# A change to a kernel

A Trainium2 kernel in raw Bass. Each change is traced through the code before it is run; then its result is given, and at the end why.

## The inputs

The reference program's inputs, by name, type and shape:

~~~text
x: float32 [64, 128, 128]
ctx_768: float32 [64, 77, 96]
mask_1x1xSxS2_bk0: bool [1, 1, 128, 77]
L0_xattn_ln_gamma: float32 [128]
L0_xattn_ln_beta: float32 [128]
L0_xattn_Wq: float32 [128, 1024]
L0_xattn_Wkv: float32 [96, 2048]
L0_xattn_Wo: float32 [1024, 128]
L0_xattn_bo: float32 [128]
L0_ffn_ln_gamma: float32 [128]
L0_ffn_ln_beta: float32 [128]
L0_ffn_fc1_q: int32 [128, 512]
L0_ffn_fc1_scales: float32 [1, 512]
L0_ffn_fc1_bias: float32 [512]
L0_ffn_fc2_q: int32 [512, 128]
L0_ffn_fc2_scales: float32 [4, 128]
L0_ffn_fc2_bias: float32 [128]
L1_xattn_Wq: float32 [128, 512]
L1_xattn_Wk: float32 [96, 512]
L1_xattn_Wv: float32 [96, 512]
L1_xattn_Wo: float32 [512, 128]
L1_xattn_bo: float32 [128]
L1_ffn_W1: float32 [512, 128]
L1_ffn_b1: float32 [512]
L1_ffn_W2: float32 [128, 512]
L1_ffn_b2: float32 [128]
L2_xattn_Wq: float32 [128, 1024]
L2_xattn_Wk: float32 [96, 1024]
L2_xattn_Wv: float32 [96, 1024]
L2_xattn_Wo: float32 [1024, 128]
L2_xattn_bo: float32 [128]
L2_ffn_gate_W: float32 [128, 8]
L2_ffn_W1: float32 [8, 128, 64]
L2_ffn_b1: float32 [8, 64]
L2_ffn_W2: float32 [8, 64, 128]
L2_ffn_b2: float32 [8, 128]
L2_ffn_Ws1: float32 [128, 64]
L2_ffn_bs1: float32 [64]
L2_ffn_Ws2: float32 [64, 128]
L2_ffn_bs2: float32 [128]
L2_ffn_route_scale: float32 []
L3_xattn_Wq: float32 [128, 128]
L3_xattn_bq: float32 [128]
L3_xattn_Wk: float32 [96, 128]
L3_xattn_bk: float32 [128]
L3_xattn_Wv: float32 [96, 128]
L3_xattn_bv: float32 [128]
L3_ffn_W1: float32 [8, 128, 512]
L3_ffn_b1: float32 [8, 512]
L3_ffn_W2: float32 [8, 512, 128]
L3_ffn_b2: float32 [8, 128]
L3_ffn_Wr: float32 [128, 8]
L3_ffn_br: float32 [8]
L3_ffn_gamma: float32 [128]
L3_ffn_beta: float32 [128]
~~~

## The kernel

This version passes the check below. Parts that the changes do not touch are left out, as marked.

~~~python
from contextlib import ExitStack
import numpy as np
import concourse.bass as bass
import concourse.mybir as mybir
F32 = mybir.dt.float32
F32R = mybir.dt.float32r
BF16 = mybir.dt.bfloat16
ALU = mybir.AluOpType
ACT = mybir.ActivationFunctionType
AX = mybir.AxisListType
ds = bass.ds
P = 128
BATCH = 64
KEYS = 77
CDIM = 96
HEAD = 64
GT = 4
GROUPS = BATCH // GT
GCOLS = GT * KEYS
EPS = 1e-5
MAGIC = 1.5 * 2.0 ** 23
BANK = 512
class Counter:
    def __init__(self, sem, credit=0):
        self.sem, self.credit, self.base = sem, credit, credit
    def claim(self, total):
        c = Claim(self.sem, self.base, self.credit, total)
        self.base += total
        return c
class Claim:
    def __init__(self, sem, base, credit, total):
        self.sem, self.base, self.credit, self.total = sem, base, credit, total
    def at(self, n):
        return n + self.base
    def free(self, n):
        return n + 1 + (self.base - self.credit)
def for_groups(eng, body, peel=1):
    with eng.Fori(0, GROUPS // 2 - peel) as i:
        body(2 * i, 0, 2 * peel)
        body(2 * i + 1, 1, 2 * peel)
    for left in range(2 * peel - 1, -1, -1):
        body(GROUPS - 1 - left, 1 - left % 2, left)
def three_passes(eng, out, lhs, rhs, start=True, stop=True):
    eng.matmul(out, lhs[0], rhs[0], start=start, stop=False)
    eng.matmul(out, lhs[0], rhs[1], start=False, stop=False)
    return eng.matmul(out, lhs[1], rhs[0], start=False, stop=stop)
def bc(ap, n):
    return ap.unsqueeze(2).broadcast_to([ap.shape[0], ap.shape[1], n])
class Core:
    def __init__(self, nc, ctx, ins, out):
        self.nc, self.ctx, self.ins, self.out = nc, ctx, ins, out
        self.x = self.sb(ctx, "x", [P, BATCH, P], F32)
        self.ident = self.sb(ctx, "ident", [P, P], F32)
        self.ident_bf = self.sb(ctx, "ident_bf", [P, P], BF16)
        self.neg_half = self.sb(ctx, "neg_half", [P, GT], F32)
        self.eps = self.sb(ctx, "eps", [P, GT], F32)
        self.stats = self.sb(ctx, "ln_stats", [P, GT, 6], F32)
        self.mean_var = self.sb(ctx, "ln_mean_var", [P, GT, 2], F32)
# ... lines 59 to 64 stand in the diff
        self.ps_t = ctx.enter_context(nc.psum_tensor("ps_t", [P, 2, BANK], F32))
        self.ps_o = ctx.enter_context(nc.psum_tensor("ps_o", [P, BANK], F32))
        self.counters = {}
        self.credits = []
    def sb(self, ctx, name, shape, dt):
        return ctx.enter_context(self.nc.sbuf_tensor(name, shape, dt))
    def bank(self, n):
        if n < 3:
            return self.ps_s[:, n, :]
        if n < 5:
            return self.ps_p[:, n - 3, :]
        return self.ps_t[:, n - 5, :] if n < 7 else self.ps_o[:, :]
    def claim(self, name, total, credit=0, owner=None):
        if name not in self.counters:
            sem = self.ctx.enter_context(self.nc.semaphore(name))
            self.counters[name] = Counter(sem, credit)
            if credit:
                self.credits.append((owner, sem, credit))
        return self.counters[name].claim(total)
    def grant(self, owner, eng):
        for who, sem, credit in self.credits:
            if who == owner:
                eng.sem_inc(sem, credit)
class Chain:
    def __init__(self, claim):
        self.claim, self.n = claim, 0
    def step(self, eng, ins):
        ins.then_inc(self.claim.sem, 1)
        self.n += 1
        eng.wait_ge(self.claim.sem, self.claim.at(self.n))
class LayerNorm:
    def __init__(self, core, twice=False, bias=None, dest=None, once=False):
        self.dest = dest or (lambda g, k: core.z[:, k, :])
        self.core, self.twice, self.bias = core, twice, bias
        self.stats_ready = core.claim("stats_ready", GT * GROUPS)
        self.stats_seen = core.claim("stats_seen", GROUPS)
        self.aggr_ready = core.claim("aggr_ready", GT * GROUPS)
        self.once = once
        self.pool_steps = 2 if not twice else 8 if once else 7
        if once:
            self.once_added = core.claim("once_added", GT * GROUPS)
        self.rstd_step = core.claim("rstd_step", self.pool_steps * GROUPS)
        self.z_ready = core.claim("z_ready", GT * GROUPS)
        self.bias_added = core.claim("bias_added", GROUPS) if bias is not None else None
    def vector_stats(self, eng, g):
        c = self.core
        for k in range(GT):
            eng.bn_stats(c.stats[:, k, :], c.x[:, ds(GT * g + k, 1), :].rearrange("p a d -> p (a d)"))\
               .then_inc(self.stats_ready.sem, 1)
        eng.wait_ge(self.stats_ready.sem, self.stats_ready.at(GT * g + GT))
# ... lines 115 to 121 stand in the diff
            ins.then_inc(self.rstd_step.sem, 1)
            n += 1
            eng.wait_ge(self.rstd_step.sem, self.rstd_step.at(self.pool_steps * g + n))
        eng.wait_ge(self.aggr_ready.sem, self.aggr_ready.at(GT * g + GT))
        step(eng.tensor_tensor(c.ln_var[:, :], c.mean_var[:, :, 1], c.eps[:, :], ALU.add))
        step(eng.tensor_tensor(c.rstd[:, :], c.ln_var[:, :], c.neg_half[:, :], ALU.pow))
        if self.twice:
            step(eng.tensor_tensor(c.ln_var[:, :], c.mean_var[:, :, 1], c.rstd[:, :], ALU.mult))
            step(eng.tensor_tensor(c.ln_var[:, :], c.ln_var[:, :], c.rstd[:, :], ALU.mult))
            step(eng.tensor_tensor(c.ln_var[:, :], c.ln_var[:, :], c.eps[:, :], ALU.add))
# ... lines 132 to 138 stand in the diff
        c = self.core
        eng.wait_ge(self.z_ready.sem, self.z_ready.at(GT * g + GT))
        xg = c.x[:, ds(GT * g, GT), :]
        eng.tensor_tensor(xg, xg, self.bias[:, :].unsqueeze(1).broadcast_to([P, GT, P]), ALU.add)\
           .then_inc(self.bias_added.sem, 1)
# ... lines 144 to 159 stand in the diff
    TILES = BATCH // PARTS
    def __init__(self, core, ctx, name):
        self.core = core
        self.stats = core.sb(ctx, name + "_stats", [P, BATCH, 6], F32)
        self.mv = core.sb(ctx, name + "_mean_var", [P, BATCH, 2], F32)
        self.rstd = core.sb(ctx, name + "_rstd", [P, BATCH], F32)
        self.stats_ready = core.claim("stats_ready", BATCH)
        self.stats_seen = core.claim("stats_seen", self.PARTS)
        self.aggr_ready = core.claim("aggr_ready", BATCH)
        self.std_ready = core.claim("std_ready", self.PARTS)
        self.rstd_ready = core.claim("rstd_step", self.PARTS)
    def mean_of(self, b):
        return self.mv[:, ds(b, 1), :].rearrange("p a s -> p (a s)")[:, 0:1]
    def rstd_of(self, b):
        return self.rstd[:, ds(b, 1)]
    def vector(self, eng):
        row = lambda t, b: t[:, ds(b, 1), :].rearrange("p a d -> p (a d)")
        def invert(q):
            part = self.rstd[:, self.TILES * q:self.TILES * (q + 1)]
            eng.wait_ge(self.std_ready.sem, self.std_ready.at(q + 1))
            eng.reciprocal(part, part).then_inc(self.rstd_ready.sem, 1)
        for q in range(self.PARTS):
            with eng.Fori(self.TILES // GT * q, self.TILES // GT * (q + 1)) as g:
                for k in range(GT):
                    eng.bn_stats(row(self.stats, GT * g + k), row(self.core.x, GT * g + k))\
                       .then_inc(self.stats_ready.sem, 1)
            eng.wait_ge(self.stats_ready.sem, self.stats_ready.at(self.TILES * (q + 1)))
            eng.sem_inc(self.stats_seen.sem, 1)
            for b in range(self.TILES * q, self.TILES * (q + 1)):
                eng.bn_aggr(self.mv[:, b, :], self.stats[:, b, :]).then_inc(self.aggr_ready.sem, 1)
            if q > 0:
                invert(q - 1)
        invert(self.PARTS - 1)
        self.wait(eng)
    def scalar(self, eng):
        for q in range(self.PARTS):
            part = slice(self.TILES * q, self.TILES * (q + 1))
            eng.wait_ge(self.aggr_ready.sem, self.aggr_ready.at(self.TILES * (q + 1)))
            eng.activation(self.rstd[:, part], self.mv[:, part, 1], ACT.Sqrt, bias=self.core.eps[:, 0:1])\
               .then_inc(self.std_ready.sem, 1)
    def wait(self, eng, part=PARTS - 1):
        eng.wait_ge(self.rstd_ready.sem, self.rstd_ready.at(part + 1))
class SavedLayerNorm(LayerNorm):
    def __init__(self, core, batch, bias=None, dest=None):
        self.core, self.batch, self.bias, self.once = core, batch, bias, False
        self.dest = dest or (lambda g, k: core.z[:, k, :])
        self.z_ready = core.claim("z_ready", GT * GROUPS)
        self.bias_added = core.claim("bias_added", GROUPS) if bias is not None else None
    def vector_stats(self, eng, g):
        pass
    def pool(self, eng, g):
        pass
    def vector_z(self, eng, g):
        for k in range(GT):
            b = GT * g + k
            eng.tensor_scalar(self.dest(g, k), self.core.x[:, ds(b, 1), :].rearrange("p a d -> p (a d)"),
                              self.batch.mean_of(b), self.batch.rstd_of(b), ALU.subtract, ALU.mult)\
               .then_inc(self.z_ready.sem, 1)
class Phase:
    def sync(self, eng):
        pass
    def gpsimd(self, eng):
        pass
    def scalar(self, eng):
        pass
    def vector(self, eng):
        pass
    def tensor(self, eng):
        pass
class Setup(Phase):
    PER = 6
    BANKS = -(-BATCH // PER)
    RING = 4
    def __init__(self, core):
        self.core = core
        ctx = core.ctx
        self.scope = ExitStack()
        core.ct_scope = ExitStack()
        ctx.callback(core.ct_scope.close)
        core.ct_hi = core.sb(core.ct_scope, "ct_hi", [CDIM, BATCH * KEYS], F32R)
        core.ct_lo = core.sb(core.ct_scope, "ct_lo", [CDIM, BATCH * KEYS], F32R)
# ... lines 241 to 269 left out
        eng.affine_select(out=c.ident[:, :], in_=c.ident[:, :], compare_op=ALU.not_equal, fill=1.0,
                          base=0, pattern=[[-1, P]], channel_multiplier=1)\
# ... lines 272 to 307 left out
class CrossAttention(Phase):
# ... lines 309 to 314 left out
    def __init__(self, core, name, heads, wq, wk, wv, wo, bo, before, twice=False,
                 gamma=None, beta=None, mask=None, setup=None):
        self.core, self.name, self.heads, self.before = core, name, heads, before
# ... lines 318 to 338 left out
        sb, ctx = core.sb, ExitStack()
# ... lines 340 to 382 left out
        self.ln = LayerNorm(core, twice, self.bias)
# ... lines 384 to 442 left out
        par, k = i // GT, i % GT
# ... lines 444 to 453 left out
        sem = self.w_loaded.sem
# ... lines 455 to 493 left out
        n, sem = P * self.full, self.val_in[t % 2].sem
# ... lines 495 to 534 left out
    def scores(self, eng, t, zt, keys, first=False):
# ... lines 536 to 554 left out
    def tensor(self, eng):
# ... lines 556 to 621 left out
        with eng.Fori(0, self.WINDOWS - 1) as w:
# ... lines 623 to 628 left out
    def copy_values(self, eng, u, bank, w, v):
        unit, n = v // 2, self.value_rows(v)
        slot, turn = unit % self.STAGES, unit // self.STAGES
        if v % 2 == 0 and not (isinstance(w, int) and w == 0 and turn == 0):
# ... lines 633 to 667 left out
    def scalar(self, eng):
# ... lines 669 to 712 left out
        with eng.Fori(0, self.WINDOWS - 1) as w:
            window(w, False)
        window(self.WINDOWS - 1, True)
    def shift(self, eng, t, par):
# ... lines 717 to 719 left out
        for b in range(self.NB):
            h0, nh = self.head_span(b)
            bank = by_head(c.ps_s[:, b, 0:nh * KEYS], nh)
            dest = by_head(self.e[:, par, h0 * KEYS:(h0 + nh) * KEYS], nh)
            source.append((h0, nh, dest if self.masked else bank, dest))
            eng.wait_ge(self.scores_ready.sem, self.scores_ready.at(self.NB * t + b + 1))
            if self.masked:
                eng.tensor_tensor(dest, bank, self.mask_add[:, :].unsqueeze(1).broadcast_to([P, nh, KEYS]),
# ... lines 728 to 734 left out
        for b, (h0, nh, src, dest) in enumerate(source):
            eng.wait_ge(self.max_ready.sem, self.max_ready.at(self.NB * t + b + 1))
            eng.tensor_tensor(dest, src, bc(self.mx[:, h0:h0 + nh], KEYS), ALU.subtract)\
# ... lines 738 to 758 left out
    def vector(self, eng):
# ... lines 760 to 788 left out
        self.ln.vector_z(eng, 0)
# ... lines 790 to 793 left out
        def body(g, par, left):
            last = left == 0
            for k in range(GT):
# ... lines 797 to 800 left out
                if not last and k == 1:
                    self.ln.vector_z(eng, g + 1)
# ... lines 803 to 809 left out
        for_groups(eng, body)
        eng.wait_ge(self.res_done.sem, self.res_done.at(BATCH))
        eng.sem_inc(self.done.sem, 1)
    def gpsimd(self, eng):
# ... lines 814 to 828 left out
        with eng.Fori(0, self.WINDOWS - 2) as w:
# ... lines 830 to 839 left out
class Hidden(Phase):
    RING = 4
    row_bias = False
    def setup(self, before, widths, func, ln, gated=False):
        core = self.core
        self.before, self.widths, self.func, self.gated = before, widths, func, gated
        self.C = len(widths)
        cl = core.claim
        self.ln = ln
# ... lines 849 to 859 left out
        sb = self.core.sb
# ... lines 861 to 873 left out
    def hidden(self, eng, g, par, first=False):
# ... lines 875 to 887 left out
    def output(self, eng, g, par, tiles=range(GT)):
# ... lines 889 to 891 left out
            self.add_bias(eng, par)
        for k in tiles:
            o = self.obank(par)[:, k * P:(k + 1) * P]
            for c in range(self.C):
                w = self.widths[c]
                mm = eng.matmul(o, self.hid[0:w, par, c, k * P:(k + 1) * P], self.w2[0:w, c, :],
                                start=c == 0 and not self.row_bias,
                                stop=c == self.C - 1 and not self.gated and (k == GT - 1 or not self.row_bias))
            if self.gated:
                mm = self.gated_bias(eng, g, par, k, o)
        if GT - 1 in tiles:
            mm.then_inc(self.out_done.sem, 1)
    def add_bias(self, eng, par):
        pass
    def turn_gates(self, eng, g, par, which):
        pass
    def tensor_walk(self, eng):
        self.turn_z(eng, 0, 0)
        self.hidden(eng, 0, 0, True)
        self.turn_gates(eng, 0, 0, range(5))
        self.turn_z(eng, 1, 1)
        def step(g, par, left):
            if left > 0:
                self.hidden(eng, g + 1, 1 - par)
                self.turn_gates(eng, g + 1, 1 - par, (0, 1))
            if left > 1:
                self.turn_z(eng, g + 2, par)
            self.output(eng, g, par, (0, 1))
            if left > 0:
                self.turn_gates(eng, g + 1, 1 - par, (2, 3))
            self.output(eng, g, par, (2, 3))
            if left > 0:
                self.turn_gates(eng, g + 1, 1 - par, (4,))
        for_groups(eng, step)
    def copy_zt(self, eng, g, par, first=False):
        if not first:
            eng.wait_ge(self.zt_split.sem, self.zt_split.at(g))
        eng.wait_ge(self.zt_turned.sem, self.zt_turned.at(g + 1))
        src = self.core.bank(5)
        if self.affine is not None:
            ins = eng.activation(self.zt[:, :], src, ACT.Identity, scale=self.affine[:, 0:1],
                                 bias=self.affine[:, 1:2])
        else:
            ins = eng.activation(self.zt[:, :], src, ACT.Copy)
        ins.then_inc(self.zt_copied.sem, 1)
    def activate(self, eng, g, par, first=False):
        eng.wait_ge(self.added.sem, self.added.free(g))
        for c in range(self.C):
            w = self.widths[c]
            eng.wait_ge(self.hid_done.sem, self.hid_done.at(self.C * g + c + 1))
            eng.activation(self.hid[0:w, par, c, :], self.hbank(c)[0:w, :], self.func,
                           bias=self.b1[0:w, c:c + 1]).then_inc(self.act_done.sem, 1)
    def scalar_walk(self, eng):
        self.copy_zt(eng, 0, 0, True)
        self.activate(eng, 0, 0, True)
        self.copy_zt(eng, 1, 1)
        def step(g, par, left):
            if left > 0:
                self.activate(eng, g + 1, 1 - par)
            if left > 1:
                self.copy_zt(eng, g + 2, par)
                self.stage_gates(eng, g + 2, par)
        for_groups(eng, step)
    def stage_gates(self, eng, g, par):
        pass
    def split_zt(self, eng, g, par):
        eng.wait_ge(self.zt_copied.sem, self.zt_copied.at(g + 1))
        hi, lo = (p[:, par, :] for p in self.zt_parts)
        eng.tensor_copy(hi, self.zt[:, :]).then_inc(self.zt_hi_done.sem, 1)
        eng.wait_ge(self.zt_hi_done.sem, self.zt_hi_done.at(g + 1))
        eng.tensor_tensor(lo, self.zt[:, :], hi.bitcast(F32), ALU.subtract).then_inc(self.zt_split.sem, 1)
    def apply_gates(self, eng, g, par, which=range(5)):
        pass
    def add_output(self, eng, g, par):
        c = self.core
        eng.wait_ge(self.out_done.sem, self.out_done.at(g + 1))
        if self.ln.bias_added is not None:
            eng.wait_ge(self.ln.bias_added.sem, self.ln.bias_added.at(g + 1))
        if self.ln.once:
            eng.wait_ge(self.ln.once_added.sem, self.ln.once_added.at(GT * g + GT))
# ... lines 972 to 992 stand in the diff
                self.apply_gates(eng, g + 1, 1 - par, (0, 1))
            if left > 1:
# ... lines 995 to 1000 stand in the diff
        eng.sem_inc(self.done.sem, 1)
    def gpsimd(self, eng):
        eng.wait_ge(self.before.sem, self.before.at(1))
        self.ln.pool(eng, 0)
        self.wait_bias(eng)
        self.ln.pool_bias(eng, 0)
        with eng.Fori(1, GROUPS) as g:
            self.ln.pool(eng, g)
            self.ln.pool_bias(eng, g)
class SiluFfn(Hidden):
    F = 512
    row_bias = True
    LOW = 32
    def __init__(self, core, before):
        self.core = core
        self.i = {k[len("L0_ffn_"):]: v for k, v in core.ins.items() if k.startswith("L0_ffn_")}
        C = self.F // P
        sb, ctx = core.sb, ExitStack()
        self.affine = sb(ctx, "f0_gb", [P, 2], F32)
        self.b1 = sb(ctx, "f0_b1", [P, C], F32)
        self.bias = sb(ctx, "f0_b2", [P, P], F32)
        self.q1 = sb(ctx, "f0_q1", [P, self.F], mybir.dt.int32)
        self.q2 = sb(ctx, "f0_q2", [P, C, P], mybir.dt.int32)
        self.s1 = sb(ctx, "f0_s1", [P, self.F], F32)
        self.w2 = self.s2 = sb(ctx, "f0_w2", [P, C, P], F32)
        self.w1 = [sb(ctx, f"f0_w1{h}", [P, self.F], F32R) for h in ("hi", "lo")]
        self.ones = sb(ctx, "f0_ones", [P, P], F32R)
        self.bias_rows = sb(ctx, "f0_bias_rows", [P, GT, P], F32R)
        self.setup(before, [P] * C, ACT.Silu, LayerNorm(core, True, None, once=True))
        self.buffers(ctx, "f0_")
        ctx.close()
        self.loaded = core.claim("w_loaded", 16 * 9)
        self.rows_clear = core.claim("rows_clear", 2)
        self.prep = core.claim("prep_step", 9)
    def sync(self, eng):
        i = self.i
        eng.wait_ge(self.before.sem, self.before.at(1))
        with self.core.nc.allow_non_contiguous_dma("small columns"):
            for dst, src in (
                    (self.q1[:, :], i["fc1_q"]), (self.s1[:, :], i["fc1_scales"][0].partition_broadcast(P)),
                    (self.q2[:, :, :], i["fc2_q"].rearrange("(c p) d -> p c d", p=P)),
                    (self.s2[:, :, :].rearrange("p c d -> p (c d)"),
                     i["fc2_scales"].rearrange("c d -> (c d)").partition_broadcast(P)),
                    (self.affine[:, 0:1], i["ln_gamma"].unsqueeze(1)),
                    (self.affine[:, 1:2], i["ln_beta"].unsqueeze(1)),
                    (self.b1[:, :], i["fc1_bias"].rearrange("(c p) -> p c", p=P))):
                eng.dma_start(dst, src).then_inc(self.loaded.sem, 16)
        eng.wait_ge(self.rows_clear.sem, self.rows_clear.at(1))
        for row in (0, self.LOW):
            eng.dma_start(self.bias[row:row + 1, :], i["fc2_bias"].unsqueeze(0)).then_inc(self.loaded.sem, 16)
    def gpsimd(self, eng):
# ... lines 1052 to 1059 stand in the diff
    def vector(self, eng):
        eng.wait_ge(self.before.sem, self.before.at(1))
        self.ln.vector_stats(eng, 0)
        eng.wait_ge(self.loaded.sem, self.loaded.at(16 * 9))
        p = self.prep
        for q, s in ((self.q1, self.s1), (self.q2, self.s2)):
            q, s = q[:], s[:]
            eng.scalar_tensor_tensor(out=s, in0=q, scalar=-128.0, in1=s, op0=ALU.add, op1=ALU.mult)\
               .then_inc(p.sem, 1)
        eng.wait_ge(p.sem, p.at(2))
        eng.tensor_scalar(self.s2[:], self.s2[:], 0.5, None, ALU.mult).then_inc(p.sem, 1)
        eng.tensor_scalar(self.bias[:, :], self.bias[:, :], 0.5, None, ALU.mult).then_inc(p.sem, 1)
        eng.wait_ge(p.sem, p.at(4))
        eng.tensor_copy(self.w1[0][:], self.s1[:]).then_inc(p.sem, 1)
        eng.wait_ge(p.sem, p.at(5))
        eng.tensor_tensor(self.w1[1][:], self.s1[:], self.w1[0][:].bitcast(F32), ALU.subtract)\
           .then_inc(p.sem, 1)
        bias = self.bias[:, :].unsqueeze(1).broadcast_to([P, GT, P])
        low = slice(self.LOW, 2 * self.LOW)
        eng.tensor_copy(self.bias_rows[:, :, :], bias).then_inc(p.sem, 1)
        eng.tensor_scalar(self.ones[:, :], self.core.ident[:, :], 0.0, 1.0, ALU.mult, ALU.add).then_inc(p.sem, 1)
        eng.wait_ge(p.sem, p.at(8))
        eng.tensor_tensor(self.bias_rows[low], bias[low], self.bias_rows[low].bitcast(F32), ALU.subtract)\
           .then_inc(p.sem, 1)
        self.vector_walk(eng)
    def tensor(self, eng):
        eng.wait_ge(self.before.sem, self.before.at(1))
        eng.wait_ge(self.prep.sem, self.prep.at(9))
        self.tensor_walk(eng)
    def scalar(self, eng):
        eng.wait_ge(self.before.sem, self.before.at(1))
        eng.wait_ge(self.loaded.sem, self.loaded.at(16 * 9))
        self.scalar_walk(eng)
class QuantFfn(Phase):
    F = 512
    def __init__(self, core, before):
        self.core, self.before = core, before
        i = core.ins
        self.src = {k: i["L1_ffn_" + k] for k in ("W1", "b1", "W2", "b2")}
        self.C = C = self.F // P
        sb, ctx = core.sb, ExitStack()
        n = lambda s: "f1_" + s
        self.w = sb(ctx, n("w"), [P, 2, C, P], F32)
        self.wq = sb(ctx, n("wq"), [P, 2, C, P], BF16)
        self.wt = sb(ctx, n("wt"), [P, 2, C, P], BF16)
        self.b1 = sb(ctx, n("b1"), [P, C], F32)
        self.bias = sb(ctx, n("b2"), [P, P], F32)
        self.zall = sb(ctx, n("z"), [P, BATCH, P], F32)
        self.zq = sb(ctx, n("zq"), [P, 2, GT, P], BF16)
        self.zqt = sb(ctx, n("zqt"), [P, GROUPS * GT * P], BF16)
        self.zu = sb(ctx, n("zu"), [P, 2, GT * P], F32)
        self.h = sb(ctx, n("h"), [P, 2, C, GT * P], F32)
        self.hq = sb(ctx, n("hq"), [P, 2, C, GT * P], BF16)
        self.rng = sb(ctx, n("rng"), [P, 2, 2, GROUPS], F32)
        self.red = sb(ctx, n("red"), [P, 3, 2], F32)
        self.all = sb(ctx, n("all"), [P, 3, 2], F32)
        self.sc = sb(ctx, n("sc"), [P, 2, 8], F32)
        self.ws = sb(ctx, n("ws"), [P, 2, 2], F32)
        ctx.close()
        cl, G = core.claim, GROUPS
        self.loaded = cl("w_loaded", 16 * 4)
        self.ln = LayerNorm(core, False, self.bias,
                            lambda g, k: self.zall[:, ds(GT * g + k, 1), :].rearrange("p a d -> p (a d)"))
        self.chain = Chain(cl("quant_step", 60))
        self.reduce_ready = cl("reduce_ready", 3)
        self.reduced = cl("reduced", 3)
        self.wq_ready = cl("wq_ready", 1)
        self.wt_turned = cl("turned", 2)
        self.wt_ready = cl("wt_ready", 2)
        self.scale_ready = cl("scale_ready", 2)
        self.zq_step = cl("zq_step", 3 * G)
        self.zq_turned = cl("zt_turned", G)
        self.zqt_ready = cl("zt_copied", G)
        self.hid_done = cl("hid_done", 2 * C * G)
        self.act_done = cl("act_done", 2 * C * G)
        self.ranged = cl("ranged", 2 * G)
        self.hq_step = cl("hq_step", 3 * G)
        self.out_done = cl("out_done", G)
        self.added = cl("added", G, credit=2, owner="vector")
        self.done = cl("phase_done", 1)
    def sync(self, eng):
        s, sem = self.src, self.loaded.sem
# ... lines 1142 to 1147 left out
    def gpsimd(self, eng):
# ... lines 1149 to 1155 left out
        with eng.Fori(0, GROUPS) as g:
# ... lines 1157 to 1189 left out
    def vector(self, eng):
# ... lines 1191 to 1206 left out
        with eng.Fori(0, GROUPS - 1) as g:
            self.ln.vector_z(eng, g)
# ... lines 1209 to 1211 left out
        self.ln.vector_z(eng, GROUPS - 1)
# ... lines 1213 to 1226 left out
        def step(g, par, left):
            if left > 1:
                eng.wait_ge(self.zqt_ready.sem, self.zqt_ready.at(g + 1))
                quantise_z(g + 2, par)
            range_h(g, par)
        for_groups(eng, step)
# ... lines 1233 to 1241 left out
        def step(g, par, left):
            if left > 0:
                quantise_h(g + 1, 1 - par)
            eng.wait_ge(self.out_done.sem, self.out_done.at(g + 1))
            xg = c.x[:, ds(GT * g, GT), :].rearrange("p k d -> p (k d)")
            eng.scalar_tensor_tensor(out=xg, in0=c.bank(7 - 3 * par), scalar=self.sc[:, 1, 4:5], in1=xg,
                                     op0=ALU.mult, op1=ALU.add).then_inc(self.added.sem, 1)
        for_groups(eng, step)
# ... lines 1250 to 1256 left out
    def tensor(self, eng):
# ... lines 1258 to 1281 left out
        def step(g, par, left):
            if left > 1:
                turn_z(g + 2, par)
            if left > 0:
                eng.wait_ge(self.zqt_ready.sem, self.zqt_ready.at(g + 2))
                hidden(g + 1, g + 1)
        for_groups(eng, step)
        hidden(0, GROUPS)
        def step(g, par, left):
            if left > 0:
                hidden(g + 1, GROUPS + g + 1)
            eng.wait_ge(self.hq_step.sem, self.hq_step.at(3 * g + 3))
            eng.wait_ge(self.added.sem, self.added.free(g))
            for k in range(GT):
                for j in range(C):
                    mm = eng.matmul(c.bank(7 - 3 * par)[:, k * P:(k + 1) * P],
                                    self.hq[:, par, j, k * P:(k + 1) * P], self.wt[:, 1, j, :],
                                    start=(j == 0), stop=(j == C - 1))
            mm.then_inc(self.out_done.sem, 1)
        for_groups(eng, step)
    def scalar(self, eng):
# ... lines 1303 to 1323 left out
        def step(g, par, left):
            if left > 1:
                copy_z(g + 2, par)
            if left > 0:
                eng.wait_ge(self.ranged.sem, self.ranged.at(2 * (GROUPS + g)))
                gelu(g + 1, 1 - par)
        for_groups(eng, step)
# ... lines 1331 to 1333 left out
        def step(g, par, left):
            if left > 1:
                eng.wait_ge(self.hq_step.sem, self.hq_step.at(3 * g + 3))
                gelu(GROUPS + g + 2, par)
        for_groups(eng, step)
class TopTwo:
    def __init__(self, core, ctx, name, chain, parts=P, tiles=BATCH):
        sb, self.shape = core.sb, [parts, tiles, 8]
# ... lines 1342 to 1367 left out
class GatedFfn(Hidden):
# ... lines 1369 to 1372 left out
        self.core = core
        i = {k[len("L2_ffn_"):]: v for k, v in core.ins.items() if k.startswith("L2_ffn_")}
        self.i = i
        sb, ctx = core.sb, ExitStack()
# ... lines 1377 to 1416 left out
        i, sem = self.i, self.loaded.sem
# ... lines 1418 to 1433 left out
    def gpsimd(self, eng):
# ... lines 1435 to 1437 left out
        with eng.Fori(0, GROUPS) as g:
# ... lines 1439 to 1444 left out
    def tensor(self, eng):
# ... lines 1446 to 1456 left out
        def step(g, par, left):
            if left > 0:
                turn(g + 1, 1 - par)
            eng.wait_ge(self.zs_copied.sem, self.zs_copied.at(g + 1))
            for k in range(GT):
                mm = eng.matmul(c.ps_o[:, ds(self.E * GT * g + self.E * k, self.E)],
                                self.zs[:, par, k * P:(k + 1) * P], self.gw[:, :], start=True, stop=True)
            if left == 0:
                mm.then_inc(self.logit_done.sem, 1)
        for_groups(eng, step)
# ... lines 1467 to 1488 left out
    def scalar(self, eng):
# ... lines 1490 to 1493 left out
        def step(g, par, left):
            eng.wait_ge(self.zs_turned.sem, self.zs_turned.at(g + 1))
            eng.activation(self.zs[:, par], c.ps_t[:, par, :], ACT.Copy).then_inc(self.zs_copied.sem, 1)
        for_groups(eng, step)
# ... lines 1498 to 1504 left out
    def apply_gates(self, eng, g, par, which=range(5)):
# ... lines 1506 to 1516 left out
    def vector(self, eng):
# ... lines 1518 to 1521 left out
        def form(g, par, left):
            self.par = par
            eng.wait_ge(self.zs_turned.sem, self.zs_turned.at(g - 1))
            self.ln0.vector_z(eng, g)
        for_groups(eng, form)
# ... lines 1527 to 1549 left out
class WideAttention(Phase):
    def __init__(self, core, before):
        self.core, self.before = core, before
        i = {k[len("L3_xattn_"):]: v for k, v in core.ins.items() if k.startswith("L3_xattn_")}
        self.i = i
        sb, ctx = core.sb, ExitStack()
# ... lines 1556 to 1575 left out
        self.ln = LayerNorm(core, False, self.bias)
# ... lines 1577 to 1592 left out
        i, sem = self.i, self.loaded.sem
# ... lines 1594 to 1599 left out
    def gpsimd(self, eng):
        eng.wait_ge(self.before.sem, self.before.at(1))
        eng.wait_ge(self.loaded.sem, self.loaded.at(16 * 6))
        with eng.Fori(0, GROUPS) as g:
            self.ln.pool(eng, g)
            self.ln.pool_bias(eng, g)
    def tensor(self, eng):
# ... lines 1607 to 1609 left out
        def prepare(g, par, first=False):
# ... lines 1611 to 1628 left out
        def scores(g, par, first=False):
# ... lines 1630 to 1638 left out
        def step(g, par, left):
            if left > 0:
                prepare(g + 1, 1 - par)
            eng.wait_ge(self.probs_ready.sem, self.probs_ready.at(g + 1))
            for k in range(GT):
                mm = eng.transpose(c.bank(6)[0:KEYS, k * P:(k + 1) * P],
                                   self.e[:, par, k * KEYS:(k + 1) * KEYS], c.ident[:, :])
            mm.then_inc(self.pt_turned.sem, 1)
            if left > 0:
                scores(g + 1, 1 - par)
            eng.wait_ge(self.pt_copied.sem, self.pt_copied.at(g + 1))
            eng.wait_ge(self.copied.sem, self.copied.at(5 * g + 5))
            eng.wait_ge(self.added.sem, self.added.at(g))
            for k in range(GT):
                mm = eng.matmul(c.bank(7)[:, k * P:(k + 1) * P], self.pt[:, par, k, :], self.v[:, par, k, :],
                                start=True, stop=True)
            mm.then_inc(self.out_done.sem, 1)
        for_groups(eng, step)
    def scalar(self, eng):
# ... lines 1658 to 1678 left out
        def step(g, par, left):
            if left > 0:
                prepare(g + 1, 1 - par)
            eng.wait_ge(self.pt_turned.sem, self.pt_turned.at(g + 1))
            eng.activation(self.pt[:, par].rearrange("p k t -> p (k t)"), c.bank(6)[0:KEYS, :], ACT.Copy)\
               .then_inc(self.pt_copied.sem, 1)
            if left > 0:
                exponentials(g + 1, 1 - par)
        for_groups(eng, step)
# ... lines 1688 to 1703 left out
    def vector(self, eng):
# ... lines 1705 to 1713 left out
        self.ln.vector_z(eng, 0)
        self.ln.vector_stats(eng, 1)
        self.softmax_front(eng, 0, 0)
        self.ln.vector_z(eng, 1)
        self.softmax_back(eng, 0, 0)
        def step(g, par, left):
            if left > 1:
                self.ln.vector_stats(eng, g + 2)
            if left > 0:
                self.softmax_front(eng, g + 1, 1 - par)
            if left > 1:
                self.ln.vector_z(eng, g + 2)
            eng.wait_ge(self.out_done.sem, self.out_done.at(g + 1))
            eng.wait_ge(self.ln.bias_added.sem, self.ln.bias_added.at(g + 1))
            xg = c.x[:, ds(GT * g, GT), :].rearrange("p k d -> p (k d)")
            eng.tensor_tensor(xg, c.bank(7), xg, ALU.add).then_inc(self.added.sem, 1)
            if left > 0:
                self.softmax_back(eng, g + 1, 1 - par)
        for_groups(eng, step)
        eng.wait_ge(self.added.sem, self.added.at(GROUPS))
        eng.sem_inc(self.done.sem, 1)
class RoutedFfn(Phase):
# ... lines 1736 to 1741 left out
        self.core, self.before = core, before
        self.i = {k[len("L3_ffn_"):]: v for k, v in core.ins.items() if k.startswith("L3_ffn_")}
        core.ct_scope.close()
        sb, ctx, E, F = core.sb, ExitStack(), self.E, self.F
# ... lines 1746 to 1825 left out
        i, sem = self.i, self.loaded.sem
# ... lines 1827 to 1838 left out
    def gpsimd(self, eng):
# ... lines 1840 to 1842 left out
        def finish(g, par):
            eng.wait_ge(self.y_aggr.sem, self.y_aggr.at(GT * g + GT))
            eng.tensor_tensor(c.ln_var[:, :], self.mv[:, :, 1], c.eps[:, :], ALU.add)\
               .then_inc(self.y_rstd.sem, 1)
            eng.wait_ge(self.y_rstd.sem, self.y_rstd.at(2 * g + 1))
            eng.tensor_tensor(self.yr[:, par], c.ln_var[:, :], c.neg_half[:, :], ALU.pow)\
# ... lines 1849 to 1859 left out
        for_groups(eng, lambda g, par, left: finish(g, par))
        eng.wait_ge(self.y_pool.sem, self.y_pool.at(3 * GROUPS))
        eng.sem_inc(self.done.sem, 1)
    def tensor(self, eng):
# ... lines 1864 to 1924 left out
        def step(g, par, left):
            for j in range(U):
                u = U * g + j
                if j < U - A:
                    hidden(u + A, j + A, par)
                elif left > 0:
                    if j == U - A:
                        eng.wait_ge(self.zt_split.sem, self.zt_split.at(g + 2))
                    hidden(u + A, j + A - U, 1 - par)
                if j < U - 1 or left > 0:
                    turn(u + 1, (j + 1) % U)
                output(u, j, g, par)
                if j == 2 and left > 0:
                    turn_z(g + 1, 1 - par)
        for_groups(eng, step)
    def scalar(self, eng):
# ... lines 1941 to 1968 left out
        def step(g, par, left):
            for j in range(U):
                u = U * g + j
                if j < U - 1 or left > 0:
                    scaled(u + 1, j + 1)
                if j < U - A or left > 0:
                    gelu(u + A, j + A)
                if j == 2 and left > 0:
                    copy_zt(g + 1, 1 - par)
        for_groups(eng, step)
    def vector(self, eng):
# ... lines 1980 to 1988 left out
        def make_z(g, par, tiles=range(GT)):
# ... lines 1990 to 2009 left out
        eng.scalar_tensor_tensor(out=self.zmean[:, :], in0=c.bank(3)[:, 0:BATCH], scalar=-1.0 / P,
                                 in1=self.zmean[:, :], op0=ALU.mult, op1=ALU.add)\
# ... lines 2012 to 2051 left out
        def y_sum(g, par, first=False):
# ... lines 2053 to 2077 left out
        def step(g, par, left, first=False, second=False):
            old = 1 - par
            for j in range(U):
                u = U * g + j
                if j == 4 and left > 0:
                    split_low(g + 1, old)
                if j < U - A or left > 0:
                    add_b1(u + A, j + A)
                if j == 0 and not first:
                    y_sum(g - 1, old, second)
                    eng.wait_ge(self.y_ready.sem, self.y_ready.at(g))
                if j == 0 and left > 0:
                    stage_experts(g + 1, old)
                if j in (0, 1) and left > 0:
                    make_z(g + 1, old, range(2 * j, 2 * j + 2))
                if j == 2 and not first:
                    y_statistics(g - 1, old)
                if j == 3 and left > 0:
                    split_high(g + 1, old)
                if j == 4 and not first:
                    y_aggregate(g - 1)
                if j in (6, 7) and not first:
                    y_norm(g - 1, old, range(2 * j - 12, 2 * j - 10))
        step(0, 0, 2, True)
        step(1, 1, 2, second=True)
        with eng.Fori(1, GROUPS // 2 - 1) as i:
# ... lines 2104 to 2113 left out
        core = Core(nc, ctx, ins, out)
# ... lines 2115 to 2191 left out
~~~

## The check

Each version is built for the chip and then run in the instruction-level simulator with its race detector on. The run must end, and the outputs must be finite and agree with the reference within bounds. A version can fail by a data race, a semaphore race, a deadlock, NaN or inf, wrong values, a read of memory that it has not written, or a refusal by the build. The simulator fills memory that was never written with NaN and refuses most reads of bytes that still belong to an earlier tile. The race detector takes semaphore waits and drains, with what follows from them, as order. Queue order serves between TensorE's matmuls and transposes, except in the row-tile case below; on another engine it does not order a compute instruction's write after an earlier compute instruction's read, whatever the distance. It also counts as data races, when nothing orders them, two engines on one PSUM bank and 32-partition quadrant, reads included; two matmuls from different row tiles of one tiling mode into one bank and quadrant; and two Pool instructions in which different Q7 cores both read or both write the same 16 partitions, the cores being counted from each operand's start partition. A wait on an engine's compute instruction covers its earlier compute instructions. Most reads of SBUF or PSUM bytes last written under another tensor's name are refused, padding included.

## Change 1, to the kernel above

~~~diff
--- before.py
+++ after.py
@@ -59,6 +59,7 @@
         self.ln_var = self.sb(ctx, "ln_var", [P, GT], F32)
         self.rstd = self.sb(ctx, "ln_rstd", [P, GT], F32)
         self.rstd2 = self.sb(ctx, "ln_rstd2", [P, GT], F32)
+        self.std2 = self.sb(ctx, "ln_std2", [P, 2, GT], F32)
         self.z = self.sb(ctx, "z", [P, GT, P], F32)
         self.ps_s = ctx.enter_context(nc.psum_tensor("ps_s", [P, 3, BANK], F32))
         self.ps_p = ctx.enter_context(nc.psum_tensor("ps_p", [P, 2, BANK], F32))
@@ -115,7 +116,7 @@
         eng.sem_inc(self.stats_seen.sem, 1)
         for k in range(GT):
             eng.bn_aggr(c.mean_var[:, k, :], c.stats[:, k, :]).then_inc(self.aggr_ready.sem, 1)
-    def pool(self, eng, g):
+    def pool(self, eng, g, par=0):
         c, n = self.core, 0
         def step(ins):
             nonlocal n
@@ -132,7 +133,7 @@
             step(eng.tensor_tensor(c.rstd2[:, :], c.ln_var[:, :], c.neg_half[:, :], ALU.pow))
             step(eng.tensor_tensor(c.rstd[:, :], c.rstd[:, :], c.rstd2[:, :], ALU.mult))
             if self.once:
-                step(eng.tensor_tensor(c.rstd2[:, :], c.ln_var[:, :], c.rstd2[:, :], ALU.mult))
+                step(eng.tensor_tensor(c.std2[:, par, :], c.ln_var[:, :], c.rstd2[:, :], ALU.mult))
     def pool_bias(self, eng, g):
         if self.bias is None:
             return
@@ -144,16 +145,18 @@
     def vector_z(self, eng, g):
         c = self.core
         eng.wait_ge(self.rstd_step.sem, self.rstd_step.at(self.pool_steps * g + self.pool_steps))
+        if self.once and not (isinstance(g, int) and g == 0):
+            eng.wait_ge(self.once_added.sem, self.once_added.at(GT * g))
         for k in range(GT):
             xk = c.x[:, ds(GT * g + k, 1), :].rearrange("p a d -> p (a d)")
             eng.tensor_scalar(self.dest(g, k), xk, c.mean_var[:, k, 0:1], c.rstd[:, k:k + 1],
                               ALU.subtract, ALU.mult).then_inc(self.z_ready.sem, 1)
-    def vector_once(self, eng, g):
+    def vector_once(self, eng, g, par):
         c = self.core
         for k in range(GT):
             xk = c.x[:, ds(GT * g + k, 1), :].rearrange("p a d -> p (a d)")
             eng.wait_ge(self.z_ready.sem, self.z_ready.at(GT * g + k + 1))
-            eng.scalar_tensor_tensor(out=xk, in0=self.dest(g, k), scalar=c.rstd2[:, k:k + 1], in1=xk,
+            eng.scalar_tensor_tensor(out=xk, in0=self.dest(g, k), scalar=c.std2[:, par, k:k + 1], in1=xk,
                                      op0=ALU.mult, op1=ALU.add).then_inc(self.once_added.sem, 1)
 class BatchStats:
     PARTS = 4
@@ -972,21 +975,22 @@
         xg = c.x[:, ds(GT * g, GT), :]
         eng.tensor_tensor(xg, self.obank(par).rearrange("p (k d) -> p k d", k=GT), xg, ALU.add)\
            .then_inc(self.added.sem, 1)
-    def form_z(self, eng, g):
-        self.ln.vector_z(eng, g)
+    def keep_once(self, eng, g, par):
         if self.ln.once:
-            self.ln.vector_once(eng, g)
+            self.ln.vector_once(eng, g, par)
     def vector_walk(self, eng):
-        self.form_z(eng, 0)
+        self.ln.vector_z(eng, 0)
         self.split_zt(eng, 0, 0)
         self.ln.vector_stats(eng, 1)
-        self.form_z(eng, 1)
+        self.keep_once(eng, 0, 0)
+        self.ln.vector_z(eng, 1)
         self.apply_gates(eng, 0, 0)
         self.split_zt(eng, 1, 1)
         self.ln.vector_stats(eng, 2)
+        self.keep_once(eng, 1, 1)
         def step(g, par, left):
             if left > 1:
-                self.form_z(eng, g + 2)
+                self.ln.vector_z(eng, g + 2)
             if left > 2:
                 self.ln.vector_stats(eng, g + 3)
             if left > 0:
@@ -995,6 +999,8 @@
                 self.split_zt(eng, g + 2, par)
             if left > 0:
                 self.apply_gates(eng, g + 1, 1 - par, (2, 3, 4))
+            if left > 1:
+                self.keep_once(eng, g + 2, par)
             self.add_output(eng, g, par)
         for_groups(eng, step, 2)
         eng.wait_ge(self.added.sem, self.added.at(GROUPS))
@@ -1052,8 +1058,7 @@
         eng.wait_ge(self.before.sem, self.before.at(1))
         eng.memset(self.bias[:, :], 0.0).then_inc(self.rows_clear.sem, 1)
         eng.wait_ge(self.rows_clear.sem, self.rows_clear.at(1))
-        with eng.Fori(0, GROUPS) as g:
-            self.ln.pool(eng, g)
+        for_groups(eng, lambda g, par, left: self.ln.pool(eng, g, par))
     def add_bias(self, eng, par):
         eng.matmul(self.obank(par), self.ones[:, :], self.bias_rows[:, :, :].rearrange("p k d -> p (k d)"),
                    start=True, stop=False)
~~~

### Trace

1. Hunks in order.
- Core gains `std2` [P, 2, GT] F32, 32 bytes per partition.
- `pool` takes `par=0`; its eighth step writes `c.std2[:, par, :]` instead of `rstd2`.
- `vector_z` gains a wait on `once_added` at GT*g when `once` is set, skipped for integer 0.
- `vector_once` takes `par` and reads `c.std2[:, par, k:k+1]`.
- `form_z` goes. `keep_once` is placed after `vector_stats` in the prologue, and before `add_output` in the step.
- SiluFfn's Pool loop becomes `for_groups(...)` with a parity.

2. `std2`, bytes and legality. Growth is 32 bytes, so no space sum is needed. It is allocated in Core beside `rstd2` and is never released between phases. `c.std2[:, par, :]` is [128, 4] fp32 in SBUF starting at partition 0, legal for Pool. `c.std2[:, par, k:k+1]` is a [P, 1] pointer scalar. The Vector operands z, x and the scalar all start in quadrant 0, so the Trainium skill's condition on two SBUF inputs in different quadrants (VectorE page) is not met.

3. Pool loop and parity. `for_groups` with peel 1 runs i = 0..6, giving g = 0..13 with par 0, 1. Then left = 1 gives g = 14, par 0, and left = 0 gives g = 15, par 1. All 16 groups run once, so `rstd_step` still gets 8*16 = 128. On Vector, peel 2 runs i = 0..5 for g = 0..11, then g = 12 (left 3, par 0), 13 (left 2, par 1), 14 and 15. `keep_once(g + 2, par)` covers groups 2..15 with the parity of the group, and the prologue does (0, 0) and (1, 1). Writer and reader use the same half.

4. First write of `std2`. `vector_z(g)` waits `rstd_step.at(8*g + 8)`, which is the completion of the write to `std2[par]`. `keep_once(g)` follows on Vector. For g = 0 that is 8, for g = 7 it is 64, for g = 15 it is 128. Each half is written under its own name before it is read.

5. Can Pool overwrite a half of `std2` still being read? `pool(g+2)` first waits `aggr_ready` at 4*(g+2)+4, incremented by `vector_stats(g+2)`. For g = 0: `keep_once(0)` precedes `vector_z(1)`, which waits `once_added` at 4, and `vector_stats(2)` comes later. For g = 1: step 0 runs `vector_z(2)`, which waits 8, and then `vector_stats(3)`. For g = 7: `vector_z(9)` waits 36, needing groups 0..8, before `vector_stats(10)`, while `pool(9)` waits for `vector_stats(9)`. That one is issued in step 6 after `vector_z(8)`, which waited 32, so `keep_once(7)` is complete. For g = 13, `vector_stats(15)` is in step 12 after `vector_z(14)`, which waited 56 = groups 0..13. Pool may run one group ahead, but that group uses the other half.

6. The z buffer is single: `core.z[:, k, :]`. Formerly the once pass read it immediately. Can `vector_z(g+1)` overwrite z before `keep_once(g)` has read it? Prologue: `keep_once(0, 0)` adds 4 to `once_added`, and `vector_z(1)` waits 4. Step 0: `vector_z(2)` waits 8. Step 13: `vector_z(15)` waits 60, from groups 0..14. The new wait orders all of these. The transposes on TensorE also read z; `split_zt(g)` waits `zt_copied.at(g + 1)`, and ScalarE increments that only after `zt_turned`, and it precedes `vector_z(g+1)`. Closed on both readers.

7. The removed placement also dropped a `z_ready` wait between `vector_z(g+2)` and `vector_stats(g+3)`. The four `tensor_scalar` instructions read `mean_var[:, k, 0:1]`, and `bn_aggr` rewrites `mean_var`. Does anything separate them now? In the step they are adjacent: `vector_z(g+2)`, then the `bn_stats` of g+3, then `eng.wait_ge(self.stats_ready.sem, ...at(GT*g+GT))`, then `bn_aggr`. The wait is on `bn_stats` instructions issued after the `tensor_scalar` ones, and a wait on an engine's compute instruction covers its earlier compute instructions. The queue order itself would not have served, but this wait does. In the prologue `split_zt` stands between as well.

8. The other operands of that neighbourhood. `bn_stats(g+3)` rewrites `c.stats`, last read by `bn_aggr(g+2)`. `vector_z(g+2)` waited on `rstd_step`, which Pool increments after waiting on `aggr_ready` for g+2, so those reads are over. `mean_var[:, :, 1]` is read by `pool(g+2)` and the same wait covers it. `rstd` is rewritten by `pool(g+3)` after `aggr_ready` of g+3, whose `bn_aggr` follows the reads in `vector_z(g+2)`. `rstd2` and `ln_var` are now touched only by Pool within this phase, and each Pool step is waited on.

9. x. `keep_once(g)` writes x rows 4g..4g+3 in place. `vector_stats(g)` read them earlier and was waited on. `vector_z(g)` read them, and `vector_once` waits `z_ready.at(4g + k + 1)` per tile. For g = 2 these are 9..12. `vector_stats(g+1)` reads other rows. `add_output(g)` waits `once_added.at(4g + 4)` before reading and writing the rows; `keep_once(g+2)` issued just before it touches rows of g+2. The value may then exceed 4g+4, but all increments come from Vector in order, and `vector_z(g+2)` has already waited 4g+8. For g = 15 the wait is 64, exactly the total 4*16, supplied in step 13.

10. Deadlock. The new wait needs increments from an earlier Vector `keep_once`, which itself needs only earlier Vector `z_ready` increments: no other engine enters. `split_zt(g+2)` needs TensorE and ScalarE progress through `hidden(g+1)` and `activate(g+1)`; `added.free(g+1)` with credit 2 needs g outputs added, meaning groups 0..g-1, finished in earlier steps. This relation is the same, because `add_output(g)` was already after `split_zt(g+2)`. Pool waits only on Vector's statistics, which precede the matching `vector_z`.

11. Other users of the class. `pool` defaults `par` to 0 and `once` is false in the other printed constructions, so the new wait and the `std2` write are not built there. `SavedLayerNorm` sets `once = False` and has its own `pool(self, eng, g)`, called without parity by `Hidden.gpsimd`. No printed line calls `form_z` any more; some GatedFfn Vector lines are left out, and they stay undecided.

12. Values. The eighth step still computes `ln_var * rstd2`, and x becomes z times that, plus x, before the output add. The arithmetic and its per-row order are as before.

13. Weighing: no fault found. The riskiest new access is `vector_z(g+1)` writing z while `keep_once(g)` may still read it, closed by the `once_added.at(GT * g)` wait. Next is `bn_aggr` after the `mean_var` reads, closed by the `stats_ready` wait. The forecast is that the version passes.

Verdict before the run: it passes the check (chance of passing: 93 in 100).

### Result

The version passed the check. It also gave the right result on a Trainium2 chip.

## Why change 1 passed

A near version failed with a data race:

~~~text
RaceCondition: Single-core race (core 0)
WRITE(z) without proper synchronization with prior op READ(z) which is DVE instruction #1167, but this WRITE is only synchronized with DVE instructions through #1166.
Prior Instruction I-5494 : DVE TensorScalarPtr wait:S[z_ready]>=65 out=[dt.float32@x_set:[[8192, 128], [1, 128]]] in=[dt.float32@z_set:[[512, 128], [1, 128]], dt.float32@ln_std2_set:[[8, 128], [1, 1]], dt.float32@x_set:[[8192, 128], [1, 128]]] op0=AluOpType.mult reverse0=False op1=AluOpType.add reverse1=False apply_transpose=False is_tensor_scalar_addr=False is_scalar_tensor_tensor=True is_tensor_tensor_scan=False negate_second_output=False  update:S[once_added]++1
[cut]
~~~

From that version to this one:

~~~diff
--- before.py
+++ after.py
@@ -146,4 +146,6 @@
         c = self.core
         eng.wait_ge(self.rstd_step.sem, self.rstd_step.at(self.pool_steps * g + self.pool_steps))
+        if self.once and not (isinstance(g, int) and g == 0):
+            eng.wait_ge(self.once_added.sem, self.once_added.at(GT * g))
         for k in range(GT):
             xk = c.x[:, ds(GT * g + k, 1), :].rearrange("p a d -> p (a d)")
~~~

The easiest place to break is the single `z` buffer. The change puts `split_zt` and `vector_stats` of the next group between `vector_z(g)` and `keep_once(g)`, so the last reader of `z` on Vector now stands close before `vector_z(g+1)` overwrites it, with at most an `add_output` of an earlier group between them. The added `eng.wait_ge(self.once_added.sem, self.once_added.at(GT * g))` makes that write wait: 4 increments for group 1, 60 for group 15.

The near version lacks only that wait. Its blamed reader waits `z_ready>=65`, multiplies `z` by `ln_std2`, adds x and updates `once_added`. This is likely `keep_once(eng, 0, 0)`, tile 0, with an earlier claim of 64. The write is likely tile 0 of `vector_z(eng, 1)`; the message does not print it. The remaining `rstd_step` wait follows Pool, which follows the `bn_aggr` instructions issued before `keep_once`. That fits order through #1166 and not #1167.

The deciding rule is the check's: on an engine other than TensorE, queue order does not order a write after an earlier read. In the kernel before the change, `vector_once` ran directly after `vector_z`. The later `vector_stats` waits and the `rstd_step` wait then covered its reads before `z` was rewritten.

The trace in hindsight. The forecast was right, and step 6 decided it: it named the single `z` buffer and closed it with the new wait, the pair the near version's message fits. Step 11 is false in one clause: `SavedLayerNorm`'s `pool` is "called without parity by `Hidden.gpsimd`". Both printed subclasses, `SiluFfn` and `GatedFfn`, define their own `gpsimd`, so they do not use that one. This does not touch the verdict.

Step 10's "credit 2" for this phase rests on the left-out part of `setup`; the printed credit stands in `QuantFfn`. Step 6's claim about the transposes rests on left-out `turn_z`. The pass does not show the credit's value, but it shows no deadlock and no race on `z` in the simulator, and it settles the open question in step 11 about remaining callers of `form_z`.

To carry over. When a read of a single shared buffer on Vector is moved later, past waits that used to cover it, check that a wait or an explicit drain still covers it before the next overwrite, such as a wait on that read's own increment or on that of a later Vector compute instruction. A wait whose chain ends at instructions issued before the read does not cover it.
